# A change to a kernel

A Trainium2 kernel in Tile. Each change is traced through the code before it is run; then its result is given, and at the end why.

## The inputs

From the reference program:

~~~python
kernel_name = 'mk_adj_resnorm_d2_adj_512_36f99a'
def setup_inputs(seed: int = 0):
    np.random.seed(seed)
    _w = jnp.asarray
    def _rec_inputs():
        import jax
        import jax.numpy as jnp
        _gk = jax.random.key(seed)
        x = -0.0005207 + 1.001 * jax.random.normal(jax.random.fold_in(_gk, 1), (4096, 512), jnp.float32)
        _a = jax.random.bernoulli(jax.random.fold_in(_gk, 2), 0.000976562, (4096, 4096))
        adj = _a.astype(jnp.int32)
        return x, adj
    x, adj = _rec_inputs()
    def _L0_gnn_setup():
        import jax, jax.numpy as jnp
        import numpy as np
        N = 4096
        F_IN = 512
        F_OUT = 64
        HEADS = 8
        ALPHA = 0.2
        NEG_INF = -9000000000000000.0
        key = jax.random.key(seed)
        k1, k2, k3, k4 = jax.random.split(key, 4)
        x = jax.random.normal(k1, (N, F_IN), dtype=jnp.float32)
        adj = jax.random.randint(k2, (N, N), 0, 2, dtype=jnp.int32)
        limW = 1.414 * float(np.sqrt(6.0 / (F_IN + F_OUT)))
        lima = 1.414 * float(np.sqrt(6.0 / (2 * F_OUT + 1)))
        W = jax.random.uniform(k3, (HEADS, F_IN, F_OUT), minval=-limW, maxval=limW, dtype=jnp.float32)
        a = jax.random.uniform(k4, (HEADS, 2 * F_OUT), minval=-lima, maxval=lima, dtype=jnp.float32)
        return {'x': x, 'adj': adj, 'W': W, 'a': a}
    _L0_gnn_all = _L0_gnn_setup()
    _L0_gnn_in = {k: v for k, v in _L0_gnn_all.items() if k in ('W', 'a', )}
    del _L0_gnn_all
    def _L1_gnn_setup():
        import jax, jax.numpy as jnp
        import numpy as np
        N, D_IN, D_OUT = (8192, 512, 512)
        key = jax.random.key(seed)
        ks = jax.random.split(key, 8)
        scale_in = 1.0 / np.sqrt(D_IN)
        scale_cat = 1.0 / np.sqrt(2 * D_OUT)
        return {'x': jax.random.normal(ks[0], (N, D_IN), dtype=jnp.float32), 'adj': jax.random.randint(ks[1], (N, N), 0, 2, dtype=jnp.int32), 'W_self': jax.random.uniform(ks[2], (D_IN, D_OUT), jnp.float32, -scale_in, scale_in), 'b_self': jax.random.uniform(ks[3], (D_OUT,), jnp.float32, -scale_in, scale_in), 'W_nb': jax.random.uniform(ks[4], (D_IN, D_OUT), jnp.float32, -scale_in, scale_in), 'b_nb': jax.random.uniform(ks[5], (D_OUT,), jnp.float32, -scale_in, scale_in), 'W_comb': jax.random.uniform(ks[6], (2 * D_OUT, D_OUT), jnp.float32, -scale_cat, scale_cat), 'b_comb': jax.random.uniform(ks[7], (D_OUT,), jnp.float32, -scale_cat, scale_cat)}
    _L1_gnn_all = _L1_gnn_setup()
    _L1_gnn_in = {k: v for k, v in _L1_gnn_all.items() if k in ('W_self', 'b_self', 'W_nb', 'b_nb', 'W_comb', 'b_comb', )}
    del _L1_gnn_all
    return {
        "x": x,
        "adj": adj,
        "L0_gnn_W": _L0_gnn_in["W"],
        "L0_gnn_a": _L0_gnn_in["a"],
        "L1_gnn_W_self": _L1_gnn_in["W_self"],
        "L1_gnn_b_self": _L1_gnn_in["b_self"],
        "L1_gnn_W_nb": _L1_gnn_in["W_nb"],
        "L1_gnn_b_nb": _L1_gnn_in["b_nb"],
        "L1_gnn_W_comb": _L1_gnn_in["W_comb"],
        "L1_gnn_b_comb": _L1_gnn_in["b_comb"],
    }
~~~

## The kernel

This version passes the check below. Parts that the changes do not touch are left out, as marked.

~~~python
from contextlib import ExitStack
from itertools import chain
import concourse.bass as bass
import concourse.tile as tile
from concourse import mybir
from concourse.bass import ts
from concourse.masks import make_identity
from concourse._compat import with_exitstack
F32 = mybir.dt.float32
BF16 = mybir.dt.bfloat16
I8 = mybir.dt.int8
I32 = mybir.dt.int32
AF = mybir.ActivationFunctionType
OP = mybir.AluOpType
AX = mybir.AxisListType
PSUM = bass.MemoryType.PSUM
P = 128
# ... lines 18 to 32 left out
G = 4
# ... lines 34 to 36 left out
def kernel_body(
# ... lines 38 to 43 left out
    w_self: bass.AP,
    b_self: bass.AP,
    w_nb: bass.AP,
# ... lines 47 to 50 left out
):
    nc = tc.nc
    flag_pool = ctx.enter_context(tc.tile_pool(name="flag", bufs=1))
    flag = flag_pool.tile([1, 1], I32, name="flag")
    listed_layers(tc, flag, x, adj, w0, a0, w_self, b_self, w_nb, b_nb, w_comb, b_comb, out)
    fl = nc.values_load(flag[0:1, 0:1])
    with tc.If(fl > 0):
        dense_layers(tc, x, adj, w0, a0, w_self, b_self, w_nb, b_nb, w_comb, b_comb, out)
@with_exitstack
def listed_layers(
# ... lines 61 to 67 left out
    w_self: bass.AP,
    b_self: bass.AP,
    w_nb: bass.AP,
# ... lines 71 to 74 left out
):
    nc = tc.nc
    N, FIN = x.shape
    H, _, D = w0.shape
    NB = N // P
    FB = FIN // P
    HD = H * D
    HH = HD // 2
    FW = H + HD + H
    HW = FW // 2
    TW = H + HD
    SEG = 8
    SC = N // SEG
    RG = P // SEG
    NG = P // RG
    NH = 2
# ... lines 91 to 97 stand in the diff
    t1 = tc.dram_tile([N + 2, HD], F32, name="t1")
    xt = tc.dram_tile([N, FIN], F32, name="xt")
    const = ctx.enter_context(tc.tile_pool(name="const", bufs=1))
    ps = ctx.enter_context(tc.tile_pool(name="ps", bufs=1, space=PSUM))
    small = ctx.enter_context(tc.tile_pool(name="small", bufs=3))
    nc.scalar.preload_act_table_set("natural_log_exp_and_others")
    ident = const.tile([P, P], F32, name="ident")
    make_identity(nc, ident)
    triu = const.tile([P, P], BF16, name="triu")
    nc.gpsimd.memset(triu, 1.0)
    nc.gpsimd.affine_select(
        out=triu, in_=triu, compare_op=OP.is_gt, fill=0.0, base=0, pattern=[[1, P]],
        channel_multiplier=-1,
    )
    iota = const.tile([P, KH * P + 1], F32, name="iota")
    nc.gpsimd.iota(
# ... lines 114 to 123 left out
    nc.vector.tensor_scalar(
        scale, scale, float(SHIFT // SC), float(1 << 23), OP.add, OP.mult
# ... lines 126 to 140 left out
    tmp_cm = tc.tile_pool(name="tmp", bufs=1)
    tmp = tmp_cm.__enter__()
# ... lines 143 to 153 left out
    nc.vector.tensor_scalar(isnt, pidx[0:2, 0:1], -1.0, 1.0, OP.mult, OP.add)
    nc.vector.tensor_scalar(c_hi, c_hi, isnt, None, OP.mult)
    nc.vector.scalar_tensor_tensor(
        cols[0:2, :], c_lo, pidx[0:2, 0:1], c_hi, OP.mult, OP.add
# ... lines 158 to 167 left out
    inv_n = const.tile([P, 1], F32, name="inv_n")
    nc.scalar.mul(inv_n, onec, 1.0 / N)
    xs = const.tile([P, NB, FIN], F32, name="xs")
    fmax = const.tile([P, NB, 1], F32, name="fmax")
    lst = const.tile([P, NB, KL + 2 + 1 + H], F32, name="lst")
    nc.vector.tensor_scalar(
        lst[:, :, KL + 2 : KL + 3], pidx[:, 0:1].unsqueeze(1).to_broadcast([P, NB, 1]), 1.0,
        None, OP.add,
# ... lines 176 to 184 left out
        lim, [[P, NE]], base=LE * P + 2, channel_multiplier=0,
        allow_small_or_imprecise_dtypes=True,
    )
    nc.vector.tensor_scalar(lim, lim, float(LX * P + 2), None, OP.min)
    idxe = const.tile([P, NE, KS], U32, name="idxe")
    idxl = const.tile([P, NE], U32, name="idxl")
    esl = const.tile([P, NE, 2], F32, name="esl")
    endl = const.tile([P, NE], F32, name="endl")
    m1 = const.tile([P, FB, HD], F32, name="m1")
    brow = const.tile([P, HD], F32, name="brow")
    tmp_cm.__exit__(None, None, None)
    def pads(wp):
        pad = wp.tile([P, FW], F32, name="row", bufs=2)
        nc.vector.memset(pad[0:1, 0:H], -BIG)
        nc.vector.memset(pad[0:1, H:FW], 0.0)
# ... lines 200 to 210 stand in the diff
    def load_bias():
        brw = small.tile([2 * FB, P], F32, name="brw", bufs=1)
        for k in range(2):
            nc.scalar.dma_start(
                brw[k * FB : (k + 1) * FB, :], (b_self, b_nb)[k].rearrange("(c p) -> c p", p=P)
# ... lines 216 to 246 stand in the diff
            nxt = turned(wr, c + 1, place(c + 1)) if c + 1 < FB else None
            mp = ps.tile([P, HD], F32, name="tp", bufs=1)
            for d in range(FB):
                nc.tensor.matmul(
# ... lines 251 to 257 stand in the diff
        bt = ps.tile([P, 2 * FB], F32, name="sm", bufs=2)
        nc.tensor.transpose(bt, brw, ident[0 : 2 * FB, 0 : 2 * FB])
        bcol = small.tile([P, 2 * FB], F32, name="bcol", bufs=1)
        nc.scalar.copy(bcol, bt)
        return bcol
    def fold_bias(loaded, bcol):
        for d in range(FB):
            nc.vector.scalar_tensor_tensor(
                brow, loaded[1][:, d, :], bcol[:, d : d + 1], brow, OP.mult, OP.add
            )
            yield
    def sum_bias():
        bp = ps.tile([P, HD], F32, name="sm", bufs=2)
        nc.tensor.matmul(bp, lhsT=ones, rhs=brow, start=True, stop=True)
        nc.scalar.copy(brow, bp)
# ... lines 273 to 287 stand in the diff
        for c in range(FB):
            nc.tensor.matmul(
                pw, lhsT=xT[:, c, :], rhs=w_sb[:, c, k * HW : (k + 1) * HW],
                start=(c == 0), stop=(c == FB - 1),
            )
        nc.vector.tensor_copy(row[:, k * HW : (k + 1) * HW], pw)
    def node_rest(b, row):
        nc.vector.tensor_copy(lst[:, b, KL + 3 :], row[:, TW:FW])
        nc.vector.tensor_reduce(
            fmax[:, b, 0:1], row[:, 0:H], AX.X, OP.max, apply_absolute_value=True
        )
# ... lines 299 to 312 stand in the diff
        for k in range(2):
            pq = ps.tile([1, HW], F32, name="sm", bufs=2)
            for c in range(FB):
                nc.tensor.matmul(
                    pq, lhsT=xm[:, c : c + 1], rhs=w_sb[:, c, k * HW : (k + 1) * HW],
                    start=(c == 0), stop=(c == FB - 1),
                )
            nc.vector.tensor_copy(
                mr[0:1, k * HH : (k + 1) * HH], pq[:, (1 - k) * H : (1 - k) * H + HH]
            )
            if k == 0:
                nc.vector.tensor_copy(mf, pq[:, 0:H])
                yield
        nc.gpsimd.dma_start(t0[1:2, 0:H], mf)
        nc.gpsimd.dma_start(t0[1:2, H:TW], mr[0:1, 0:HD])
        yield
# ... lines 329 to 336 left out
    def mask_adj(b, h):
        ab = masks[b, h] = bp.tile([P, NG // NH, SC], BF16, name="ab", bufs=3)
        nc.scalar.activation(
            ab, loads.pop((b, h)), AF.Relu, accum_out=asum[:, b, h : h + 1]
        )
    def key_bank(b):
        key = keys[b] = ps.tile(
            [P, SC], F32, name=("key", "nm")[b % 2], bufs=(1, 2)[b % 2]
        )
        if b not in FIRST:
            nc.scalar.copy(key, colf)
    def fold_adj(b, dp):
        key = keys[b]
        ab = [masks.pop((b, h)) for h in range(NH)]
        for k in range(0 if b in FIRST else 1, 3):
            for t in range(P // 32):
                nc.tensor.matmul(
                    key[ts(t, 32), :],
# ... lines 355 to 359 left out
        if b % G == 0:
            kks[b // G] = dp.tile([P, G, 3, NC], F32, name="kk", bufs=2)
    def max_keys(b):
        kk = kks[b // G][:, b % G, 0, :]
        key = keys.pop(b)
        for q in range(4):
            nc.vector.max(kk[:, q * 8 : (q + 1) * 8], key[:, ts(q, P)])
    def decode(b0, dp, place):
        bs = slice(b0, b0 + G)
        kk = kks.pop(b0 // G)
        for k in range(2):
            top = dp.tile([P, G, NC], I32, name="top", bufs=1)
# ... lines 372 to 375 left out
        yield
        kf = kk.rearrange("p g a c -> p (g a c)")
        ki = dp.tile([P, G * 3 * NC], I32, name="ki", bufs=1)
        nc.vector.tensor_copy(ki, kf)
        nc.vector.tensor_scalar(ki, ki, SC - 1, None, OP.bitwise_and)
        yield
        ke = dp.tile([P, G * 3 * NC], I32, name="ke", bufs=1)
        nc.vector.tensor_scalar(ke, kf.bitcast(I32), 23, None, OP.logical_shift_right)
        kj = dp.tile([P, G, 3 * NC], F32, name="kj", bufs=1)
        nc.vector.scalar_tensor_tensor(
            kj.rearrange("p g c -> p (g c)"), ke, float(SC), ki, OP.mult, OP.add
        )
        yield
        nb = dp.tile([P, G, KL], F32, name="nb", bufs=1)
        for g in range(G):
# ... lines 391 to 393 left out
            yield
        va = dp.tile([P, G, KL], F32, name="va", bufs=1)
        nc.vector.tensor_scalar(va, nb, float(SHIFT), None, OP.is_ge)
        nc.vector.tensor_reduce(deg[:, bs], va, AX.X, OP.add)
        L = lst[:, bs, :]
        nc.vector.scalar_tensor_tensor(
            L[:, :, 0:KL], nb, float(2 - SHIFT), va, OP.add, OP.mult
        )
        nc.vector.tensor_scalar(L[:, :, 0:1], L[:, :, 0:1], 1.0, None, OP.max)
        nc.vector.tensor_scalar(idx[:, bs, 0:K0], L[:, :, 0:K0], float(N + 1), None, OP.min)
        nx = dp.tile([P, G], BF16, name="nx", bufs=1)
        nc.vector.tensor_scalar(nx, deg[:, bs], float(K0), 0.0, OP.subtract, OP.max)
        dg = dp.tile([P, G], F32, name="dg", bufs=1)
        nc.vector.tensor_scalar(dg, deg[:, bs], 1.0, None, OP.max)
        nc.vector.reciprocal(L[:, :, KL + 1], dg)
        for k in range(3):
            yield
        po = ps.tile([P, G], F32, name="sm", bufs=2)
# ... lines 412 to 414 left out
        sts = []
        for b in range(b0, b0 + G):
            io, off, en = iota[:, 0 : KH * P], lst[:, b, KL : KL + 1], end[:, b : b + 1]
            lt = dp.tile([P, KH * P], F32, name="lt", bufs=1)
            st = place(b)
            nc.vector.tensor_scalar(lt, io, en, None, OP.is_lt)
            nc.vector.scalar_tensor_tensor(st, io, off, lt, OP.is_ge, OP.mult)
            sts.append(st)
            yield
        pe = ps.tile([P, G, KH, EX + H], F32, name="sm", bufs=2)
        for g in range(G):
            for k in range(KH):
                nc.tensor.matmul(
                    pe[:, g, k, :], lhsT=sts[g][:, ts(k, P)], rhs=lst[:, b0 + g, K0:],
# ... lines 429 to 438 stand in the diff
        nc.vector.tensor_tensor(
            kx, pidx.unsqueeze(1).to_broadcast([P, G, KH]), es[:, bs, :, KX], OP.subtract
        )
        jk = dp.tile([P, G * KH, KX], F32, name="jk", bufs=1)
        nc.vector.tensor_tensor(
            jk, iota[:, 0:KX].unsqueeze(1).to_broadcast([P, G * KH, KX]),
            kx.rearrange("p g k -> p (g k)").unsqueeze(2).to_broadcast([P, G * KH, KX]),
            OP.is_equal,
        )
        nc.vector.tensor_mul(
            jk, jk, es[:, bs].rearrange("p g k c -> p (g k) c")[:, :, 0:KX]
        )
        jx = dp.tile([P, G, KH], F32, name="jx", bufs=1)
        nc.vector.tensor_reduce(jx.rearrange("p g k -> p (g k)"), jk, AX.X, OP.add)
        nc.vector.tensor_scalar(idx[:, bs, K0:KS], jx, float(N + 1), None, OP.min)
        yield
        nc.vector.tensor_tensor(
            own[:, bs].rearrange("p g k c -> p (g k) c"),
            iota[:, 1 : P + 1].unsqueeze(1).to_broadcast([P, G * KH, P]),
            es[:, bs].rearrange("p g k c -> p (g k) c")[:, :, KX + 2 : KX + 3].to_broadcast(
                [P, G * KH, P]
# ... lines 460 to 462 left out
        yield
    def late_lists(dp, place):
# ... lines 465 to 469 left out
        nc.vector.tensor_reduce(nl, lv, AX.X, OP.add)
# ... lines 471 to 476 left out
        nc.vector.tensor_tensor(idxe, ie, ic, OP.mult)
        tl = dp.tile([P, NE, KL + 3], F32, name="tl", bufs=1)
        nc.vector.tensor_copy(tl, lst[:, 0:NE, 0 : KL + 3])
        yield
        po = ps.tile([P, NE], F32, name="sm", bufs=2)
# ... lines 482 to 484 left out
        for b in range(NE):
            lt = dp.tile([P, KH * P], F32, name="lt", bufs=1)
            nc.vector.tensor_scalar(lt[:, 0:P], iota[:, 0:P], endl[:, b : b + 1], None, OP.is_lt)
            nc.vector.scalar_tensor_tensor(
                place[:, b, :], iota[:, 0:P], tl[:, b, KL : KL + 1], lt[:, 0:P], OP.is_ge, OP.mult
            )
            if b % 2:
                yield
        pe = ps.tile([P, NE, KL + 3], F32, name="sm", bufs=2)
        for b in range(NE):
            nc.tensor.matmul(pe[:, b, :], lhsT=place[:, b, :], rhs=tl[:, b, :], start=True, stop=True)
# ... lines 496 to 508 left out
        nc.vector.tensor_reduce(jx, lv, AX.X, OP.add)
        nc.vector.tensor_scalar(idxl, jx, float(N + 1), None, OP.min)
        yield
    def owners(b, pool):
        s = pool.tile([P, KH, P], F32, name="own", bufs=4)
        for k in range(KH):
            E = es[:, b, k, :]
            nc.vector.tensor_scalar(
                s[:, k, :], iota[:, 1 : P + 1], E[:, KX + 2 : KX + 3],
                E[:, KX + 1 : KX + 2], OP.is_equal, OP.mult,
# ... lines 519 to 525 left out
    def gather_buffer(k):
        pool = ctx.enter_context(tc.tile_pool(name=f"gat{k}", bufs=1))
        return pool.tile([P, KS, TW], F32, name="g")
    def gather(table, b, g, at=None):
        for k in range(KS):
            rows_of(
                g[:, k, 0 : table.shape[1]], table, (idx if at is None else at)[:, b, k : k + 1]
# ... lines 533 to 538 left out
    G0, OWN, ST, E, DN, PR, Y, NM, MV, RS = ({} for _ in range(10))
    def a_owners(b, wp):
        OWN[b] = wp.tile([P, KH, P], F32, name="own", bufs=4)
        nc.scalar.copy(
            OWN[b].rearrange("p k c -> p (k c)"), own[:, b].rearrange("p k c -> p (k c)")
        )
    def a_owned(b, wp):
        ST[b] = wp.tile([P, KH, P], F32, name="st", bufs=2)
        nc.scalar.copy(ST[b].rearrange("p k c -> p (k c)"), of[:, b, :])
    def a_weights(b, wp):
# ... lines 549 to 551 left out
        nc.vector.scalar_tensor_tensor(e, e, SLOPE, e, OP.mult, OP.max)
    def a_exp(b):
        nc.scalar.activation(E[b], E[b], AF.Exp)
    def a_shared_sum(b):
        DN[b] = ps.tile([P, H], F32, name="sm", bufs=2)
# ... lines 557 to 561 left out
    def a_sum(b, wp):
        pd = DN[b]
        dn = DN[b] = wp.tile([P, H], F32, name="dn", bufs=2)
        nc.vector.tensor_reduce(
            dn, E[b][:, 0:K0, :].rearrange("p k h -> p h k"), AX.X, OP.add
# ... lines 567 to 569 left out
    def a_reach(b):
        PR[b] = ps.tile([P, KH, H], F32, name="sm", bufs=2)
# ... lines 572 to 575 left out
    def a_normed(b):
        e = E[b]
        w = E[b] = ps.tile([P, KS, H], F32, name="key", bufs=1)
        nc.vector.tensor_tensor(
            w[:, 0:K0, :], e[:, 0:K0, :], DN[b].unsqueeze(1).to_broadcast([P, K0, H]), OP.mult
        )
        nc.vector.tensor_mul(w[:, K0:KS, :], e[:, K0:KS, :], PR[b])
    def a_weigh(b, sl, to=None):
        gv = G0[b][:, sl, H:TW].rearrange("p k (h d) -> p k h d", h=H)
        nc.vector.tensor_tensor(
            gv if to is None else to.rearrange("p (k h d) -> p k h d", k=1, h=H), gv,
            E[b][:, sl].unsqueeze(3).to_broadcast([P, sl.stop - sl.start, H, D]), OP.mult,
        )
    def a_x(b):
        NM[b] = ps.tile([P, HD], F32, name="nm", bufs=2)
        nc.scalar.copy(NM[b], xs[:, b, :])
# ... lines 592 to 597 left out
    def a_adds(b, wp):
        yp = ps.tile([P, HD], F32, name="pw", bufs=2)
# ... lines 600 to 602 left out
        Y[b] = wp.tile([P, HD], F32, name="y", bufs=2)
        nc.vector.tensor_add(Y[b], yp, G0[b][:, 2, H:TW])
    def a_moments(b):
        mu = MV[b] = small.tile([P, 1], F32, name="ln_sum")
        nc.vector.scalar_tensor_tensor(
            Y[b], Y[b], 1.0, NM[b], OP.mult, OP.add, accum_out=mu
        )
    def root(b, wide):
        rs = RS[b] = small.tile([P, 1], F32, name="ln_rs")
        nc.scalar.activation(
            wide, Y[b], AF.Square, bias=MV[b], scale=-float(HD), accum_out=rs
        )
        nc.scalar.activation(rs, rs, AF.Ln, bias=eps, scale=1.0 / HD**3)
        nc.scalar.activation(rs, rs, AF.Exp, scale=-0.5)
        nc.scalar.mul(MV[b], MV[b], -1.0 / HD)
        nc.scalar.mul(MV[b], MV[b], rs)
    def norm(b, to):
        nc.scalar.activation(to, Y[b], AF.Identity, bias=MV[b], scale=RS[b])
    def a_z(b, xT, m2, wp):
        pz = ps.tile([P, HD], F32, name="pw", bufs=2)
        for c in range(FB):
            nc.tensor.matmul(
                pz, lhsT=xT[:, c, :], rhs=m2[:, c, :], start=(c == 0), stop=(c == FB - 1)
            )
        z = wp.tile([P, HD + 2 * H], F32, name="row", bufs=2)
        nc.scalar.copy(z[:, 0:HD], pz)
        nc.sync.dma_start(t1[2 + b * P : 2 + (b + 1) * P, :], z[:, 0:HD])
    def store_xT(b, xT):
        nc.sync.dma_start(xt[ts(b, P), :], xT.rearrange("p c r -> p (c r)"))
    def g_first(b, g):
        Y[b] = ps.tile([P, HD], F32, name="sm", bufs=2)
        nc.scalar.copy(Y[b], g[:, 0, 0:HD])
    def g_adds(b, g, wp):
        yp = Y[b]
        nc.vector.tensor_add(yp, yp, g[:, 1, 0:HD])
        Y[b] = wp.tile([P, HD], F32, name="y", bufs=2)
        nc.vector.tensor_add(Y[b], yp, g[:, 2, 0:HD])
    def g_bias(b):
        NM[b] = ps.tile([P, HD], F32, name="pw" if b % 2 else "nm", bufs=2)
        nc.scalar.copy(NM[b], brow)
    def load_xT(b, wp):
        xT = wp.tile([P, FB, P], F32, name="xT", bufs=2)
        nc.sync.dma_start(xT.rearrange("p c r -> p (c r)"), xt[ts(b, P), :])
        return xT
    def g_self(b, xT, m1):
        for c in range(FB):
            nc.tensor.matmul(
                NM[b], lhsT=xT[:, c, :], rhs=m1[:, c, :], start=False, stop=(c == FB - 1),
                skip_group_check=True,
            )
    def g_shared(b, g):
        for k in range(KH):
            nc.tensor.matmul(
                NM[b], lhsT=OWN[b][:, k, :], rhs=g[:, K0 + k, 0:HD],
                start=False, stop=(k == KH - 1), skip_group_check=True,
            )
    def g_late(b, gl, wq):
        ol = wq.tile([P, P], F32, name="ol", bufs=2)
        nc.vector.tensor_scalar(
            ol, iota[:, 1 : P + 1], esl[:, b, 1:2], esl[:, b, 0:1], OP.is_equal, OP.mult
# ... lines 663 to 666 left out
    def g_moments(b):
        yp = ps.tile([P, HD], F32, name="sm", bufs=2)
        nc.vector.scalar_tensor_tensor(
            yp, Y[b], lst[:, b, KL + 1 : KL + 2], NM[b], OP.mult, OP.add
        )
        mu = MV[b] = small.tile([P, 1], F32, name="ln_sum")
        nc.vector.scalar_tensor_tensor(
            Y[b], yp, 0.0, xs[:, b, :], OP.max, OP.add, accum_out=mu
        )
    def g_norm(b, wp):
        yo = wp.tile([P, HD + 2 * H], F32, name="row", bufs=2)
        root(b, yo[:, 0:HD])
        norm(b, yo[:, 0:HD])
        nc.sync.dma_start(out[ts(b, P), :], yo[:, 0:HD])
    ctx.enter_context(tc.manual_schedule())
    def some(todo):
# ... lines 683 to 690 stand in the diff
    own = oo.tile([P, NB, KH, P], U8, name="own8")
    dp_cm = tc.tile_pool(name="decode", bufs=1, side="right")
    dp = dp_cm.__enter__()
    bp_cm = tc.tile_pool(name="lists", bufs=1, side="right")
    bp = bp_cm.__enter__()
    colf = bp.tile([P, SC], F32, name="colf")
    nc.gpsimd.iota(
        colf, [[1, SC]], base=0, channel_multiplier=0, allow_small_or_imprecise_dtypes=True
    )
    ap_cm = tc.tile_pool(name="adj", bufs=1, side="right")
    ap = ap_cm.__enter__()
    xa_cm = tc.tile_pool(name="xa", bufs=1)
    xa = xa_cm.__enter__()
    w_sb = xa.tile([P, FB, FW], F32, name="w_sb")
    av = xs[:, NB - 8 : NB - 4, :]
    prs = xs[:, NB - 4 : NB, :]
    nc.scalar.dma_start(
        av[0:1, 0:2].rearrange("p k (h d) -> p k h d", h=H),
        a0.rearrange("h (k d) -> k h d", k=2).unsqueeze(0),
    )
    for h in range(H):
        nc.sync.dma_start(
            w_sb[:, :, H + h * D : H + (h + 1) * D], w0[h].rearrange("(c p) o -> p c o", p=P)
# ... lines 714 to 720 stand in the diff
    load_x(3)
    load_adj(1, ap)
    for b in range(4, XL):
# ... lines 724 to 737 stand in the diff
            by[:, a * HH : (a + 1) * HH].unsqueeze(1).to_broadcast([P, FB, HH]), OP.mult,
        )
    def summed(a, k, pr):
        f = k * TW + a * (H // 2)
        nc.vector.tensor_reduce(
            w_sb[:, :, f : f + H // 2], pr.rearrange("p c (h d) -> p c h d", d=D),
            AX.X, OP.add,
        )
    halves = [t.rearrange("p a (b c) -> p (a b) c", b=2) for t in (prs, av)]
    pr2, pr1 = halves[0][:, 0:FB], (halves[0][:, FB:], halves[1][:, FB:])
    for a in range(2):
        times(nc.gpsimd, a, pr1[a], av[:, 0])
    times(nc.vector, 0, pr2, pa[1])
    summed(0, 0, pr2)
    times(nc.vector, 1, pr2, pa[1])
# ... lines 753 to 767 stand in the diff
        if between is not None:
            fold_adj(between, dp)
            max_keys(between)
        node_half(w, 1, xT, w_sb, row)
        node_rest(w, row)
        store(w, row, nc.gpsimd)
        return row
    def on_own(b):
# ... lines 776 to 782 stand in the diff
    last = {}
    def store(w, row, eng=nc.scalar):
        eng.dma_start(t0[2 + w * P : 2 + (w + 1) * P, :], row[:, 0:TW])
    w, lists = 0, []
# ... lines 787 to 800 stand in the diff
                    mask_adj(b + 1, h)
            node_block(w, xT, None if k else b)
# ... lines 803 to 827 stand in the diff
    xa_cm.__exit__(None, None, None)
    gps = [gather_buffer(0)]
    G0[0] = gather(t0, 0, gps[0])
    mask_adj(LB, 1)
    key_bank(LB + 1)
    fold_adj(LB, dp)
    max_keys(LB)
    for h in range(NH):
        mask_adj(LB + 1, h)
    for k in range(4):
        some(lists)
    fold_adj(LB + 1, dp)
    max_keys(LB + 1)
    ap_cm.__exit__(None, None, None)
    gps.append(gather_buffer(1))
    G0[1] = gather(t0, 1, gps[1])
# ... lines 844 to 853 stand in the diff
        some(lists)
    for k in range(12):
        next(m2s)
    lists = [decode(NB - G, dp, on_last)]
    for k in range(8):
        some(lists)
    def on(b):
        return 0 <= b < NB
    XT, G1 = {}, {}
    biased = fold_bias(loaded, bcol[:, FB:])
    for i in range(-2, NB + 1):
        if on(i):
            a_moments(i)
        if on(i - 1 + GA):
# ... lines 868 to 873 left out
        if i == -1:
            for k in range(2):
                next(m2s)
# ... lines 877 to 884 left out
        if on(i):
            root(i, xs[:, i, :])
        if on(i + 2):
            a_exp(i + 2)
        if on(i):
            norm(i, xs[:, i, :])
        if on(i - 1):
            a_z(i - 1, XT.pop(i - 1), m2, wp)
# ... lines 893 to 896 left out
            store_xT(i, XT[i])
        if on(i + 2):
            a_shared_sum(i + 2)
            a_sum(i + 2, wq)
        if i == -2:
            for k in range(2):
                next(m2s)
        if on(i + 1):
            a_shared(i + 1)
        if on(i + 3):
            a_owners(i + 3, wp)
        for k in range({1: 4, 2: 2, 3: 1, 4: 1, 5: 1, 6: 1}.get(i, 0)):
            some(lists)
        if i in (-1, 0):
# ... lines 911 to 916 stand in the diff
    fp_cm.__exit__(None, None, None)
    gps = [gps[(NB + b) % GA] for b in range(GA)]
    gps += [gather_buffer(k) for k in range(GA, GB)]
    gl = ctx.enter_context(tc.tile_pool(name="late", bufs=1)).tile([P, NE, HD], F32, name="gl")
    for b in range(GA, NE):
        G1[b] = gather_early(b, gps[b])
    for b in range(NE):
        gather_late(b, gl)
    for b in range(NE, GB):
        G1[b] = gather(t1, b, gps[b])
    xT = load_xT(0, wp)
    for b in range(2):
        OWN[b] = owners(b, wp)
    for b in range(2):
        g_bias(b)
        g_first(b, G1[b])
# ... lines 933 to 938 stand in the diff
        xT = nxt
    for b in range(2):
        g_late(b, gl, wq)
    g_bias(2)
    for b in range(2):
        OWN[b + 2] = owners(b + 2, wp)
    bad = small.tile([P, 4, NB], F32, name="bad", bufs=1)
    bsum = small.tile([P, 4], F32, name="bsum", bufs=1)
    nc.vector.tensor_reduce(
        bad[:, 0, :], lst[:, :, KL + 3 :], AX.X, OP.max, apply_absolute_value=True
    )
    nc.vector.tensor_scalar(bad[:, 0, :], bad[:, 0, :], FMAX, None, OP.is_gt)
    nc.vector.tensor_scalar(bad[:, 1, :], fmax[:, :, 0], FMAX, None, OP.is_gt)
    nc.vector.tensor_scalar(bad[:, 2, :], end, float(KH * P), None, OP.is_gt)
    nc.vector.memset(bad[:, 3, :], 0.0)
    nc.vector.tensor_scalar(bad[:, 3, 0:NE], endl, float(P), None, OP.is_gt)
    nc.vector.tensor_reduce(bsum[:, 0:1], bad.rearrange("p a b -> p (a b)"), AX.X, OP.add)
    nc.vector.tensor_reduce(bsum[:, 2:3], asum.rearrange("p a b -> p (a b)"), AX.X, OP.add)
    nc.vector.tensor_reduce(bsum[:, 3:4], deg, AX.X, OP.add)
    nc.vector.tensor_sub(bsum[:, 1:2], bsum[:, 2:3], bsum[:, 3:4])
    for b in range(NB):
# ... lines 960 to 964 left out
        if b + 2 < NB:
            nxt = load_xT(b + 3, wp) if b + 3 < NB else None
            g_self(b + 2, xT, m1)
            xT = nxt
        if b + 3 < NB:
            g_bias(b + 3)
        if b > 0:
            g_norm(b - 1, wp)
        if b > 1:
            g_adds(b, G1[b], wq)
            if b + GB < NB:
                G1[b + GB] = gather(t1, b + GB, gps[b % GB])
            if b + 2 < NB:
                OWN[b + 2] = owners(b + 2, wp)
        g_moments(b)
        if b == 4:
            pf = ps.tile([1, 2], F32, name="sm", bufs=2)
            nc.tensor.matmul(pf, lhsT=onec, rhs=bsum[:, 0:2], start=True, stop=True)
            fl = small.tile([1, 2], F32, name="fl", bufs=1)
# ... lines 984 to 989 stand in the diff
    tc: tile.TileContext,
    x: bass.AP,
    adj: bass.AP,
    w0: bass.AP,
    a0: bass.AP,
    w_self: bass.AP,
    b_self: bass.AP,
    w_nb: bass.AP,
    b_nb: bass.AP,
    w_comb: bass.AP,
    b_comb: bass.AP,
    out: bass.AP,
):
    nc = tc.nc
    N, FIN = x.shape
    H, _, D = w0.shape
    NB = N // P
    FB = FIN // P
    JC = 1024
    NJ = N // JC
    JB = JC // P
    IG = 512
    NG = N // IG
    IB = IG // P
    D1 = D + 1
    HH = H // 2
    maskT_d = [
        [tc.dram_tile([P, JB, IG], I8, name=f"maskT_{c}_{g}") for g in range(NG)] for c in range(NJ)
# ... lines 1018 to 1021 left out
    const = ctx.enter_context(tc.tile_pool(name="const", bufs=1))
# ... lines 1023 to 1039 left out
    def layer_norm(y, dst, small):
# ... lines 1041 to 1048 left out
        for k in range(IB):
            nc.vector.tensor_scalar(
                dst[:, k, :], y[:, k, :], mv[:, k, 0:1], rs[:, k : k + 1], OP.subtract, OP.mult
            )
    with tc.tile_pool(name="wh", bufs=1) as whp:
        wh = whp.tile([P, NB, H, D1], F32, name="wh")
        nc.vector.memset(wh[:, :, :, D : D + 1], 1.0)
        with (
            tc.tile_pool(name="p0c", bufs=1) as p0c,
            tc.tile_pool(name="p0", bufs=3) as p0,
            tc.tile_pool(name="p0ps", bufs=2, space=PSUM) as ps,
            tc.tile_pool(name="p0cs", bufs=1, space=PSUM) as ps1,
        ):
            w_sb = p0c.tile([P, FB, H, D], F32, name="w_sb")
            for h in range(H):
                nc.scalar.dma_start(w_sb[:, :, h, :], w0[h].rearrange("(c p) o -> p c o", p=P))
# ... lines 1065 to 1067 left out
            for b in range(NB):
                xb = p0.tile([P, FIN], F32, name="xb")
                nc.sync.dma_start(xb, x[ts(b, P), :])
                tp = ps.tile([P, FB, P], F32, name="tp")
                for c in range(FB):
                    nc.tensor.transpose(tp[:, c, :], xb[:, ts(c, P)], ident)
                xT = p0.tile([P, FB, P], F32, name="xT")
                nc.scalar.copy(xT, tp)
                pw = ps.tile([P, H, D], F32, name="pw")
                for c in range(FB):
                    nc.tensor.matmul(
                        pw, lhsT=xT[:, c, :], rhs=w_sb[:, c], start=(c == 0), stop=(c == FB - 1)
                    )
                nc.scalar.copy(wh[:, b, :, 0:D], pw)
                for k, f in ((0, f1), (1, f2)):
                    pr = p0.tile([P, H, D], F32, name="pr")
                    nc.vector.tensor_mul(pr, wh[:, b, :, 0:D], a_sb[:, :, k * D : (k + 1) * D])
                    nc.vector.tensor_reduce(f[:, b, :], pr, AX.X, OP.add)
# ... lines 1086 to 1093 left out
                if b % JB == JB - 1:
                    j = b // JB
                    fr = p0.tile([H, JC], F32, name="fr")
                    for g in range(JC // 512):
                        tf = ps.tile([H, 512], F32, name="tf")
                        for k in range(4):
                            nc.tensor.transpose(
                                tf[:, ts(k, P)], f2[:, j * JB + g * 4 + k, :], ident
                            )
                        nc.scalar.copy(fr[:, ts(g, 512)], tf)
                    nc.scalar.dma_start(f2_d[j], fr)
            for k in range(2):
                nc.scalar.copy(csum[:, k * HH : (k + 1) * HH, :], cs[k])
        nc.vector.tensor_scalar(f2_08, f2, 1.0 - SLOPE, None, OP.mult)
        nc.vector.tensor_scalar(f2_02, f2, SLOPE, None, OP.mult)
        with (
            tc.tile_pool(name="p1c", bufs=1) as p1c,
            tc.tile_pool(name="p1b", bufs=2) as p1b,
            tc.tile_pool(name="p1", bufs=3) as p1,
            tc.tile_pool(name="p1ps", bufs=4, space=PSUM) as ps,
            tc.tile_pool(name="p1pt", bufs=2, space=PSUM) as pst,
        ):
            fm = p1c.tile([P, NB, H, NJ], F32, name="fm")
            dgc = p1c.tile([P, NB, NJ], F32, name="dgc")
            for c in range(NJ):
                f2b = p1b.tile([P, H, JC], F32, name="f2b")
                nc.scalar.dma_start(f2b, f2_d[c].partition_broadcast(P))
                for g in range(NG):
                    stage = p1b.tile([P, JB, IG], I8, name="stage")
                    for k in range(IB):
                        b = g * IB + k
                        at = p1.tile([P, JC], I32, name="at", bufs=4)
                        nc.sync.dma_start(at, adj[ts(b, P), ts(c, JC)])
# ... lines 1127 to 1131 left out
                        nc.scalar.activation(
                            jk, mk, AF.Identity, accum_out=dgc[:, b, c : c + 1]
                        )
                        tp = ps.tile([P, JB, P], BF16, name="tpm")
                        for q in range(JB):
                            nc.tensor.transpose(tp[:, q, :], mk[:, ts(q, P)], identb)
                        nc.scalar.activation(
                            stage[:, :, ts(k, P)], tp, AF.Identity, bias=neg1, scale=2.0
                        )
                        for h in range(H):
                            jv = p1.tile([P, JC], BF16, name="jv", bufs=2)
                            nc.vector.tensor_tensor_reduce(
                                jv, ng, f2b[:, h, :], 1.0, -3e38, OP.add, OP.max,
# ... lines 1145 to 1149 left out
            nc.vector.tensor_reduce(dg, dgc, AX.X, OP.add)
# ... lines 1151 to 1156 left out
            nc.scalar.copy(zs, tz)
            nc.sync.dma_start(dg_d, zs)
            mx = p1c.tile([P, NB, H], F32, name="mx")
            nc.vector.tensor_reduce(mx, fm, AX.X, OP.max)
            nc.vector.tensor_add(mx, mx, f1)
            nc.vector.scalar_tensor_tensor(mx, mx, SLOPE, mx, OP.mult, OP.max)
            ab = p1c.tile([P, NB, 2, H], F32, name="ab")
            nc.vector.tensor_sub(ab[:, :, 0, :], f1, mx)
            nc.vector.scalar_tensor_tensor(ab[:, :, 1, :], f1, SLOPE, mx, OP.mult, OP.subtract)
            for g in range(NG):
                ta = pst.tile([2 * H, IG], F32, name="tab")
                for k in range(IB):
                    nc.tensor.transpose(
                        ta[:, ts(k, P)],
# ... lines 1171 to 1174 left out
                nc.scalar.copy(sa, ta)
                nc.scalar.dma_start(ab_d[g], sa)
        x1p = ctx.enter_context(tc.tile_pool(name="x1", bufs=1, side="right"))
        x1 = x1p.tile([P, NB, FIN], F32, name="x1")
        with (
            tc.tile_pool(name="p2m", bufs=6) as pm,
            tc.tile_pool(name="p2b", bufs=2) as pb,
            tc.tile_pool(name="p2e", bufs=5) as pe,
            tc.tile_pool(name="p2s", bufs=2) as sm,
            tc.tile_pool(name="p2ps", bufs=3, space=PSUM) as ps,
            tc.tile_pool(name="p2pt", bufs=2, space=PSUM) as pst,
        ):
            for g in range(NG):
                mt = []
                for c in range(NJ):
                    m = pm.tile([P, JB, IG], I8, name="mt")
# ... lines 1191 to 1198 left out
                for h in range(H):
# ... lines 1200 to 1204 left out
                    acc = ps.tile([D1, IG], F32, name="acc")
                    for j in range(NB):
                        e = pe.tile([P, IG], F32, name="e")
                        nc.vector.scalar_tensor_tensor(
                            e, abb[:, 0, :], f2_08[:, j, h : h + 1], abb[:, 1, :], OP.add, OP.max
                        )
                        nc.vector.scalar_tensor_tensor(
                            e, mt[j // JB][:, j % JB, :], BIG, e, OP.mult, OP.min
# ... lines 1213 to 1216 left out
                    oT = sm.tile([D1, IG], F32, name="oT")
                    nc.scalar.copy(oT, acc)
                    to = pst.tile([P, IB, P], F32, name="to")
                    for k in range(IB):
                        nc.tensor.transpose(to[:, k, 0:D1], oT[:, ts(k, P)], ident[:D1, :D1])
                    rd = sm.tile([P, IB, 1], F32, name="rd")
                    nc.vector.reciprocal(rd, to[:, :, D : D + 1])
                    nc.vector.tensor_tensor(
# ... lines 1225 to 1227 left out
                        OP.mult,
                    )
                for k in range(IB):
                    xr = sm.tile([P, FIN], F32, name="xr")
                    nc.sync.dma_start(xr, x[ts(g * IB + k, P), :])
                    nc.vector.tensor_add(xg[:, k, :], xg[:, k, :], xr)
                layer_norm(xg, xg, sm)
    with (
        tc.tile_pool(name="p3w", bufs=1) as pw,
        tc.tile_pool(name="p3m", bufs=2) as pm,
        tc.tile_pool(name="p3", bufs=2) as p3,
        tc.tile_pool(name="p3a", bufs=1, space=PSUM) as psa,
        tc.tile_pool(name="p3ps", bufs=2, space=PSUM) as ps,
    ):
        ws = pw.tile([P, FB, FIN], F32, name="ws")
        nc.scalar.dma_start(ws, w_self.rearrange("(c p) o -> p c o", p=P))
        wn = pw.tile([P, FB, FIN], F32, name="wn")
        nc.scalar.dma_start(wn, w_nb.rearrange("(c p) o -> p c o", p=P))
        wc = pw.tile([P, 2 * FB, FIN], F32, name="wc")
        nc.scalar.dma_start(wc, w_comb.rearrange("(c p) o -> p c o", p=P))
        bc = pw.tile([P, FIN], F32, name="bc")
# ... lines 1249 to 1252 left out
        tb = ps.tile([P, 2 * FB], F32, name="mm")
# ... lines 1254 to 1256 left out
        for g in range(NG):
# ... lines 1258 to 1265 left out
            for c in range(NJ):
                mu = pm.tile([P, JB, IG], I8, name="mu")
                nc.sync.dma_start(mu, maskT_d[c][g])
                mf = pm.tile([P, JB, IG], F32, name="mf")
                nc.vector.tensor_scalar(mf[:, 0 : JB // 2], mu[:, 0 : JB // 2], 0.0, None, OP.max)
                nc.scalar.activation(mf[:, JB // 2 :], mu[:, JB // 2 :], AF.Relu)
                for q in range(JB):
                    j = c * JB + q
                    for f in range(FB):
                        nc.tensor.matmul(
                            acc[f],
                            lhsT=x1[:, j, ts(f, P)],
# ... lines 1278 to 1284 left out
            xT = p3.tile([P, FB, IG], F32, name="x1T", bufs=1)
            for f in range(FB):
                tp = ps.tile([P, IB, P], F32, name="mm")
                for k in range(IB):
                    nc.tensor.transpose(tp[:, k, :], x1[:, g * IB + k, ts(f, P)], ident)
                nc.scalar.copy(xT[:, f, :], tp)
            cb = p3.tile([P, 2 * FB, IG], F32, name="cb", bufs=1)
            for s, (w, src) in enumerate(((ws, xT), (wn, agT))):
                for d in range(FB):
                    pc = ps.tile([P, IG], F32, name="mm")
                    for f in range(FB):
                        nc.tensor.matmul(
                            pc,
                            lhsT=w[:, f, ts(d, P)],
# ... lines 1299 to 1304 left out
            y = p3.tile([P, IB, FIN], F32, name="y")
            for k in range(IB):
                po = ps.tile([P, FIN], F32, name="po")
                for q in range(2 * FB):
                    nc.tensor.matmul(
                        po,
                        lhsT=cb[:, q, ts(k, P)],
                        rhs=wc[:, q, :],
# ... lines 1313 to 1316 left out
                nc.vector.scalar_tensor_tensor(
                    y[:, k, :], y[:, k, :], 0.0, x1[:, g * IB + k, :], OP.max, OP.add
                )
            layer_norm(y, y, p3)
            nc.sync.dma_start(out[ts(g, IG), :].rearrange("(k p) d -> p k d", p=P), y)
# ... lines 1322 to 1354 left out
~~~

## The check

Each version is built for the chip and then run in the instruction-level simulator with its race detector on. The run must end, and the outputs must be finite and agree with the reference within bounds. A version can fail by a data race, a semaphore race, a deadlock, NaN or inf, wrong values, a read of memory that it has not written, or a refusal by the build. The simulator fills memory that was never written with NaN and refuses most reads of bytes that still belong to an earlier tile. Tile gives a tile its slot at its first write; tiles of one tag take their slots in the order in which the code first writes them, while other ready work may be reordered; a deadlock over slots is found when the kernel is built.

## Change 1, to the kernel above

~~~diff
--- before.py
+++ after.py
@@ -91,7 +91,7 @@
     XL = 8
     NC = 32
     EX = KX + 2 + 1
-    AHEAD = (14, 19)
+    AHEAD = (3, 7)
     FIRST = (0, 1, 3)
     LB = NB - 2
     t0 = tc.dram_tile([N + 2, TW], F32, name="t0")
@@ -200,11 +200,9 @@
         nc.scalar.dma_start(t0[0:1, :], pad[0:1, 0:TW])
         nc.scalar.dma_start(t1[0:1, :], pad[0:1, H:TW])
         nc.scalar.dma_start(t1[1:2, :], pad[0:1, H:TW])
-    def load_fold(k, w, fp, eng):
-        wr = fp.tile([P, FB, HD], F32, name="wr")
-        eng.dma_start(wr, w.rearrange("(c p) o -> p c o", p=P))
-        wc = fp.tile([P, FB, HD], F32, name="wc")
-        eng.dma_start(
+    def load_fold(k, w, wr, wc):
+        nc.sync.dma_start(wr, w.rearrange("(c p) o -> p c o", p=P))
+        nc.sync.dma_start(
             wc, w_comb[k * HD : (k + 1) * HD, :].rearrange("(c p) o -> p c o", p=P)
         )
         return wr, wc
@@ -216,31 +214,12 @@
             )
         return brw
     def turned(wr, c, wT):
-        tp = ps.tile([P, FB, P], F32, name="sm", bufs=2)
+        tp = ps.tile([P, FB, P], F32, name="key", bufs=1)
         for d in range(FB):
             nc.tensor.transpose(tp[:, d, :], wr[:, c, ts(d, P)], ident)
         nc.scalar.copy(wT, tp.rearrange("p c r -> p (c r)"))
         return wT.rearrange("p (c r) -> p c r", c=FB)
-    def fold_halves(loaded, m, place):
-        wr, wc = loaded
-        wT = turned(wr, 0, place(0))
-        yield
-        for c in range(FB):
-            for k in range(2):
-                mp = ps.tile([P, HD], F32, name="nm", bufs=2)
-                for d in range(2 * k, 2 * k + 2):
-                    nc.tensor.matmul(
-                        mp, lhsT=wT[:, d, :], rhs=wc[:, d, :], start=(d == 2 * k),
-                        stop=(d == 2 * k + 1),
-                    )
-                if k == 0:
-                    nc.scalar.copy(m[:, c, :], mp)
-                else:
-                    nc.vector.tensor_add(m[:, c, :], m[:, c, :], mp)
-                    if c + 1 < FB:
-                        wT = turned(wr, c + 1, place(c + 1))
-                yield
-    def fold_quarters(loaded, m, place):
+    def fold_weights(loaded, place):
         wr, wc = loaded
         wT = turned(wr, 0, place(0))
         for c in range(FB):
@@ -251,7 +230,7 @@
                     mp, lhsT=wT[:, d, :], rhs=wc[:, d, :], start=(d == 0), stop=(d == FB - 1)
                 )
                 if d == FB - 1:
-                    nc.scalar.copy(m[:, c, :], mp)
+                    nc.scalar.copy(wr[:, c, :], mp)
                 yield
             wT = nxt
     def bias_columns(brw):
@@ -273,15 +252,18 @@
     def load_x(b, eng=nc.sync):
         if b < NB:
             eng.dma_start(xs[:, b, :], x[ts(b, P), :])
-    def sum_x(b, xacc):
-        if b < NB:
-            nc.gpsimd.tensor_tensor(xacc, xacc, xs[:, b, :], OP.add)
-    def transposed(b, wp, tag="tp"):
-        tp = ps.tile([P, FB, P], F32, name=tag, bufs=1)
+    def transposed(b, wp, sums=None):
+        tp = ps.tile([P, FB, P], F32, name="tp", bufs=1)
         for c in range(FB):
             nc.tensor.transpose(tp[:, c, :], xs[:, b, ts(c, P)], ident)
         t = wp.tile([P, FB, P], F32, name="xT", bufs=2)
-        nc.scalar.copy(t, tp)
+        if sums is None:
+            nc.scalar.copy(t, tp)
+        else:
+            for c in range(FB):
+                nc.scalar.activation(
+                    t[:, c, :], tp[:, c, :], AF.Copy, accum_out=sums[:, c, b : b + 1]
+                )
         return t
     def node_half(b, k, xT, w_sb, row):
         pw = ps.tile([P, HW], F32, name="pw", bufs=2)
@@ -299,14 +281,10 @@
         nc.gpsimd.tensor_copy(
             f1s[:, b, 0:K0, :], lst[:, b, KL + 3 :].unsqueeze(1).to_broadcast([P, K0, H])
         )
-    def mean_row(w_sb, xacc, wp):
-        pm = ps.tile([P, FB], F32, name="sm", bufs=2)
-        for c in range(FB):
-            nc.tensor.matmul(
-                pm[:, c : c + 1], lhsT=xacc[:, ts(c, P)], rhs=inv_n, start=True, stop=True
-            )
+    def mean_row(w_sb, sums, wp):
         xm = small.tile([P, FB], F32, name="xm", bufs=1)
-        nc.vector.tensor_copy(xm, pm)
+        nc.vector.tensor_reduce(xm, sums, AX.X, OP.add)
+        nc.vector.tensor_scalar(xm, xm, 1.0 / N, None, OP.mult)
         yield
         mr = wp.tile([P, FW], F32, name="row", bufs=2)
         mf = small.tile([1, H], F32, name="mf", bufs=1)
@@ -429,10 +407,7 @@
                     start=True, stop=True,
                 )
         for g in range(G):
-            if b0 + 2 * G < LB:
-                nc.gpsimd.tensor_copy(of[:, b0 + g, :], sts[g])
-            else:
-                nc.scalar.copy(of[:, b0 + g, :], sts[g])
+            nc.scalar.copy(of[:, b0 + g, :], sts[g])
         nc.vector.tensor_copy(es[:, bs], pe[:, :, :, 0:EX])
         nc.vector.tensor_copy(f1s[:, bs, K0:KS, :], pe[:, :, :, EX:])
         kx = dp.tile([P, G, KH], F32, name="kx", bufs=1)
@@ -683,8 +658,12 @@
         for p in todo:
             next(p, None)
     wp = ctx.enter_context(tc.tile_pool(name="work", bufs=1))
+    fc_cm = tc.tile_pool(name="foldc", bufs=1, side="right")
+    fc = fc_cm.__enter__()
     fp_cm = tc.tile_pool(name="fold", bufs=1, side="right")
     fp = fp_cm.__enter__()
+    def weight(pool, name):
+        return pool.tile([P, FB, HD], F32, name=name)
     oo_cm = tc.tile_pool(name="owners", bufs=1, side="right")
     oo = oo_cm.__enter__()
     of = oo.tile([P, NB, KH * P], U8, name="of")
@@ -714,7 +693,6 @@
         )
     load_x(0, nc.scalar)
     brw = load_bias()
-    loaded = load_fold(0, w_self, fp, nc.sync)
     load_x(1)
     load_adj(0, ap)
     load_x(2)
@@ -724,14 +702,13 @@
         load_x(b)
     nc.vector.memset(brow, 0.0)
     nc.scalar.dma_start(brow[0:1, :], b_comb.rearrange("(a o) -> a o", a=1))
-    xacc = xa.tile([P, FIN], F32, name="xacc")
-    nc.gpsimd.memset(xacc, 0.0)
+    sums = xa.tile([P, FB, NB], F32, name="sums")
     pa = []
     for k in range(2):
         pa.append(ps.tile([P, HD], F32, name=("sm", "key")[k], bufs=(2, 1)[k]))
         nc.tensor.matmul(pa[k], lhsT=ones[0:1, :], rhs=av[0:1, k], start=True, stop=True)
     nc.scalar.copy(av[:, 0], pa[0])
-    xT = transposed(0, wp)
+    xT = transposed(0, wp, sums)
     def times(eng, a, pr, by):
         eng.tensor_tensor(
             pr, w_sb[:, :, H + a * HH : H + (a + 1) * HH],
@@ -753,15 +730,10 @@
     summed(1, 0, pr2)
     summed(0, 1, pr1[0])
     summed(1, 1, pr1[1])
-    m1s = fold_halves(loaded, m1, lambda c: xs[:, (NB - 12, NB - 11, NB - 4, NB - 3)[c], :])
-    next(m1s)
     key_bank(0)
     for h in range(NH):
         mask_adj(0, h)
     bcol = bias_columns(brw)
-    biased = fold_bias(loaded, bcol[:, 0:FB])
-    for b in range(XL // 2):
-        sum_x(b, xacc)
     def node_block(w, xT, between=None):
         row = wp.tile([P, FW], F32, name="row", bufs=2)
         node_half(w, 0, xT, w_sb, row)
@@ -776,7 +748,7 @@
         return wp.tile([P, KH * P], F32, name="own", bufs=4)
     def on_last(b):
         if b % G == 0:
-            last[0] = fp.tile([P, FB, HD], F32, name="wc").rearrange(
+            last[0] = weight(fc, "wc").rearrange(
                 "p c (k r) -> p (c k) r", k=2
             )
         return last[0][:, b % G, :]
@@ -787,14 +759,13 @@
     for b in range(LB - 1):
         for k in range(1 + (b in AHEAD)):
             load_x(w + k + XL)
-            sum_x(w + k + XL // 2, xacc)
         load_adj(b + 2, ap)
         if b == 4:
             pads(wp)
         for k in range(2):
             some(lists)
         for k in range(1 + (b in AHEAD)):
-            nxt = transposed(w + 1, wp)
+            nxt = transposed(w + 1, wp, sums)
             if k == 0:
                 key_bank(b + 1)
                 for h in range(NH):
@@ -803,25 +774,23 @@
             w, xT = w + 1, nxt
         for k in range(2):
             some(lists)
-        if b == 0 or b % 2:
-            next(m1s, None)
-        if 1 <= b <= 4:
-            next(biased)
         if b == 16:
             lates = late_lists(dp, fp.tile([P, FB * HD // P, P], F32, name="wr"))
         if b >= 16:
             next(lates, None)
-        if b == 25:
-            pieces = mean_row(w_sb, xacc, wp)
-        if b >= 25:
+        if b == 26:
+            pieces = mean_row(w_sb, sums, wp)
+        if b >= 26:
             next(pieces, None)
         if b % G == G - 1:
             lists = [decode(b + 1 - G, dp, on_own)]
     load_adj(LB + 1, ap)
+    next(pieces, None)
     node_block(w, xT)
     key_bank(LB)
     mask_adj(LB, 0)
-    loaded = load_fold(1, w_nb, fp, nc.sync)
+    m2 = weight(fp, "wr")
+    loaded = load_fold(1, w_nb, m2, weight(fc, "wc"))
     fold_adj(LB - 1, dp)
     max_keys(LB - 1)
     some(lists)
@@ -844,10 +813,9 @@
     bp_cm.__exit__(None, None, None)
     wq = ctx.enter_context(tc.tile_pool(name="work2", bufs=1))
     gps += [gather_buffer(k) for k in range(2, GA)]
-    m2 = loaded[0]
-    m2s = fold_quarters(
-        loaded, m2, lambda c: wp.tile([P, FW], F32, name="row", bufs=2)[:, 0:FIN]
-    )
+    def place(c):
+        return wp.tile([P, FW], F32, name="row", bufs=2)[:, 0:FIN]
+    m2s = fold_weights(loaded, place)
     a_owners(0, wp)
     a_owned(0, wq)
     for k in range(7):
@@ -911,6 +879,12 @@
             for k in range(2):
                 next(biased)
         if i == 7:
+            loaded = load_fold(0, w_self, m1, weight(fc, "wc"))
+        if 16 <= i < 20:
+            if i == 16:
+                biased = fold_bias(loaded, bcol[:, 0:FB])
+            next(biased)
+        if i == 20:
             sum_bias()
     dp_cm.__exit__(None, None, None)
     oo_cm.__exit__(None, None, None)
@@ -933,6 +907,8 @@
         g_shared(b, G1[b])
         g_adds(b, G1[b], wq)
         G1[b + GB] = gather(t1, b + GB, gps[b])
+    for _ in fold_weights(loaded, place):
+        pass
     for b in range(2):
         nxt = load_xT(b + 1, wp)
         g_self(b, xT, m1)
@@ -984,6 +960,7 @@
             nc.vector.tensor_scalar(fl, pf, 0.0, None, OP.not_equal)
             nc.vector.tensor_add(flag, fl[:, 0:1], fl[:, 1:2])
     g_norm(NB - 1, wp)
+    fc_cm.__exit__(None, None, None)
 @with_exitstack
 def dense_layers(
     ctx: ExitStack,
~~~

### Trace

1. The diff, hunk by hunk.
   - `AHEAD` goes from (14, 19) to (3, 7).
   - `load_fold` takes its two destination tiles and always issues from sync.
   - `turned` moves from PSUM tag `sm` to `key`. `fold_halves` (tag `nm`) goes. `fold_quarters` becomes `fold_weights`, in place in `wr`.
   - `sum_x` goes. `transposed` gains `sums`, filled per column by `accum_out`.
   - `mean_row` reduces `sums` on VectorE and scales by 1/N, with no matmul on `xacc`.
   - `decode` copies `of` only on ScalarE.
   - A right-side pool `foldc` holds `wc`. `wr` stays in `fold`.
   - The early self fold goes. `sums` [P, 4, 32] replaces `xacc` and its memset.
   - `mean_row` starts at b == 26, with one more `next(pieces, None)` after the loop.
   - The self weights load into `m1` at i == 7. Their bias fold runs at i = 16 to 19, `sum_bias` at 20, and the weight fold in the last layer's start. `foldc` is closed at the end.

2. Trip counts with the new `AHEAD`. NB = 4096/128 = 32, LB = 30, so the loop is `range(29)`, b = 0..28. Each trip advances `w` once, and trips 3 and 7 twice. After b = 0, w = 1. After b = 3, w = 5. After b = 7, w = 10. After b = 26, w = 29. After b = 28, w = 31. The last `node_block(w, xT)` handles 31, so all 32 blocks are served.

3. Are `xs` blocks loaded before they are transposed? Blocks 0..7 are loaded first. Trip 0 loads 8, trip 3 (w = 3) loads 11 and 12, and trip 4 (w = 5) loads 13. `transposed(w + 1)` runs seven blocks behind the load. The scratch in blocks 24..31 is first overwritten at w = 16, after the `times` and `summed` lines. Tile orders those accesses.

4. Does `turned` on `key` collide with a live tile? The nb fold's calls fall on nexts 1, 1, 5 and 9 of 16, and the first twelve come before the `for i in range(-2, NB + 1)` loop. `max_keys(LB)` has popped the last even key by then. No `a_normed` is issued yet among the printed lines. The single buffer is written, copied and released within each `turned`.

5. Do the PSUM bits survive? The fp32 transposes each clear the bank's bits and set 128 columns, by the Trainium skill's PSUM page, if each carries `first_mm`. Later users of `key` are `a_normed`, which VectorE writes, and more transposes. The accumulating `key_bank` for even blocks ends with 30, earlier. For `nm`, without `fold_halves` the first tenants are keys 1 and 3, which are in `FIRST` and run k = 0. So the two slots get their matmul seed. Closed as far as the printed lines go, since the start flags are in lines left out.

6. Is `wc` overwritten too soon? One slot is shared by the nb weights, `on_last` and the self weights. The nb fold ends with its 16th next, at i = -1, and its bias at i = 0. The `decode` yields are 3, then 4, then 3, so `place` is first reached on the 11th next. Eight were spent before the loop, so this is i = 1. Its strips are last read on the 15th, at i = 3. The self load comes at i = 7, so every earlier reader precedes it in code.

7. Does the in-place fold destroy its source? For c = 0, `nxt = turned(wr, c + 1, ...)` reads block 1 before the copy into block 0. For c = 3 no later block is read. `m1` is first written at i = 7 by the DMA, folded before `g_self(b, xT, m1)`, and Tile tracks it. The bias for self reads `wc` at i = 16..19, before `sum_bias` at 20. `brow` is read by `g_bias` later.

8. Pools. `foldc` opens before `fold`, and `fold` closes first, so the right-side order holds. `wc` keeps 4·512·4 = 8192 bytes in the last stage while `gather_buffer` calls and `gl` are added. GB and NE are in lines left out, so the total cannot be formed.

9. `accum_out` in `transposed`: ScalarE reads PSUM and writes SBUF fp32, which is legal. Copy is in every table set by the Trainium skill's page on ScalarE. Each call writes only `sums[:, c, b : b + 1]`, one column for each of four c.

10. Is `sums` full when `mean_row` reads it? The first `next(pieces, None)` runs at the end of trip b = 26. It runs the generator to its first yield, which issues `nc.vector.tensor_reduce(xm, sums, AX.X, OP.add)`. That reads all 32 columns. By step 2, the latest `transposed` issued is w = 29. `transposed(30, ...)` comes in trip 27 and `transposed(31, ...)` in trip 28.

11. Could another line fill columns 30 and 31? The old `nc.gpsimd.memset(xacc, 0.0)` is removed and nothing replaces it. `sums` is made with `xa.tile([P, FB, NB], F32, name="sums")`, and its only writers are the `accum_out` operands. Could scheduling put the later writes first? The reduce stands before them in code, so Tile treats them as writes after a read and makes them wait. All 4·2 = 8 elements per partition are therefore unwritten at the read.

12. Did the old version have the same gap? It summed `w + k + XL // 2`, four blocks in front. Before its b = 25 the lead had already passed block 31, so `xacc` was full. The new sum follows the transposes and has no such lead, while the start moved by only one trip. The extra `next` after the loop serves only the generator's later pieces, since the reduce has already been issued.

13. What the read meets: `sums` lies in the `xa` pool, opened after `tmp` closed. The bytes are either never written, thus NaN, or still those of a `tmp` tile, which the simulator refuses. Both are a read of memory this version never wrote.

14. Weighing: the `key` and `wc` reuse and the in-place fold close. The last stage's space stays open, without a sum to show it fails. The reduce over columns 30 and 31 is certain on every schedule. The forecast is a failure on a read of unwritten memory at `mean_row`, with NaN as its other possible face.

Verdict before the run: it reads memory that it has not written, or goes out of bounds (chance of passing: 4 in 100).

### Result

The version read memory that it had not written, or went out of bounds.

~~~text
RuntimeError: Attempt to read data for sbuf tensor sums_203 (id: 48) accessed memory that's partially uninitialized
~~~

## Trying a fix

Steps 10 and 11 found this fault. The message's `sums_203` is the tile `sums`, and "partially uninitialized" fits their count: the reduce issued in trip 26 follows blocks 0 to 29 only, so columns 30 and 31 are unwritten. The repair must issue `mean_row` after `transposed(31, ...)` and finish it before `xa_cm` exits.

~~~diff
--- before.py
+++ after.py
@@ -779,12 +779,9 @@
         if b >= 16:
             next(lates, None)
-        if b == 26:
-            pieces = mean_row(w_sb, sums, wp)
-        if b >= 26:
-            next(pieces, None)
         if b % G == G - 1:
             lists = [decode(b + 1 - G, dp, on_own)]
     load_adj(LB + 1, ap)
-    next(pieces, None)
+    for _ in mean_row(w_sb, sums, wp):
+        pass
     node_block(w, xT)
     key_bank(LB)
~~~

Trip 28 issues `transposed(31, ...)`, so after the loop all 32 columns have writers ahead of the reduce. The drained generator writes row 1 of `t0` before the first gather and before `xa` closes. It takes one `row` tile and two `sm` tiles in turn, and holds none across `node_block`, so space does not grow. The remaining risk is a fault in the later self fold or the `key` reuse, which the first run stopped short of. Chance of passing: 83 in 100.

The patched version passed the check.

The pass confirms that the unwritten columns were the fault and that the build and the simulator accept the later self fold and the `key` reuse; the patched version was not run on a chip. The patch cures the fault and gives up only the spread of the mean row's pieces over trips 26 to 28. The try's "must issue `mean_row` after `transposed(31, ...)`" is too strong: blocks 30 and 31 summed earlier would do too.

## Why change 1 failed

The deciding rule is in the code: a reduce over all columns has to come after the writer of each, and the tracked order keeps a later write behind an earlier read instead of moving it in front. Before the change, `nc.gpsimd.memset(xacc, 0.0)` gave every element a first write, and `sum_x` ran four blocks ahead. A chip would be harmed: the reduce would add whatever bytes lie there and omit two blocks, so the mean row written to `t0[1:2]` would be wrong (not run).

The trace in hindsight. Step 10 decided it, on the trip counts of step 2, and step 11 closed the escape.

Step 12 is false in "Before its b = 25 the lead had already passed block 31". With `AHEAD = (14, 19)`, trip 25 starts at w = 27 and sums block 27 + 4 = 31 in that same trip; before it only block 30 was reached. `xacc` was complete just ahead of `mean_row`, so the protection was real but without slack. Its last sentence is false too: `mean_row` has three yields, and trips 26, 27 and 28 issue all three pieces, so the extra `next` after the loop only ends the generator and issues nothing.

Steps 5 and 8 rested on left-out lines. The patched version keeps the `key` and `nm` use, `foldc` and the in-place fold, and passes, so the open doubts about flags and space are settled for the simulator and the build.

To carry over. When a reduce reads columns that separate trips of a loop write, for example where per-block columns replace a running sum, recount the trip at which the last column is written against the trip at which the reduce over all columns is issued.
